# A change to a kernel

A Trainium2 kernel in raw Bass. Each change is traced through the code before it is run; then its result is given, and at the end why.

## The inputs

From the reference program:

~~~python
kernel_name = 'mk_gnn_resnorm_d4_gnn_r8_40c523'
~~~

The reference program's inputs, by name, type and shape:

~~~text
x: float32 [6250, 96]
src: int32 [106250]
dst: int32 [106250]
edge_attr_96: float32 [106250, 96]
edge_weight: float32 [106250]
L0_gnn_Wq: float32 [96, 96]
L0_gnn_bq: float32 [96]
L0_gnn_Wk: float32 [96, 96]
L0_gnn_bk: float32 [96]
L0_gnn_We: float32 [96, 96]
L0_gnn_be: float32 [96]
L0_gnn_Wv: float32 [96, 96]
L0_gnn_bv: float32 [96]
L1_gnn_W_self1: float32 [96, 96]
L1_gnn_W_neigh1: float32 [96, 96]
L1_gnn_W_pool: float32 [96, 96]
L1_gnn_b_pool: float32 [96]
L1_gnn_W_self2: float32 [96, 96]
L1_gnn_W_neigh2: float32 [96, 96]
L1_gnn_g1: float32 [96]
L1_gnn_beta1: float32 [96]
L1_gnn_g2: float32 [96]
L1_gnn_beta2: float32 [96]
L2_gnn_weight: float32 [96, 96]
L2_gnn_bias: float32 [96]
L3_gnn_W: float32 [96, 96]
L3_gnn_bias: float32 [96]
L3_gnn_gamma: float32 [96]
L3_gnn_beta: float32 [96]
~~~

## The kernel

This version passes the check below. Parts that the changes do not touch are left out, as marked.

~~~python
from contextlib import ExitStack
import concourse.bass as bass
from concourse import mybir
P = 128
TQ = 4
QE = TQ * P
GQ = 4
GP = GQ // 2
GT = GQ * TQ
CT = 5
CN = CT * P
CB = 2
HEADS = 8
RJ = 8
PARTS = 3
# ... lines 16 to 24 left out
def node_tiles(n):
    body = CT * CB * P
# ... lines 27 to 31 left out
        self.sem, self.base = sem, base
def wait(eng, signal, value):
    if not isinstance(value, int) or value > 0:
        eng.wait_ge(signal.sem, value + signal.base)
def groups(eng, body, n):
    body(0, n == 1)
    if n > 2:
        with eng.Fori(1, n - 1) as i:
# ... lines 40 to 45 stand in the diff
    def did(self, ins):
        ins.then_inc(self.sem, 1)
        self.n += 1
    def settle(self, pinned=False):
        self.eng.wait_ge(self.sem, self.base + self.n)
        if pinned:
            self.eng.sem_inc(self.pin, 1)
def gnn_kernel(nc, N, E, dims, a):
    F = dims["F"]
    NT, ET = node_tiles(N), edge_tiles(E)
    NP, EP = NT * P, ET * P
    NQ, NG = ET // TQ, ET // GT
    NCH, NB = NT // CT, NT // CT // CB
    RP = ET // RJ
    D = F // HEADS
    KV, AGG, PAIR = 2 * F, F + HEADS, 2 * F
    HALF = CN // 2
    assert RP <= P and F % 32 == 0 and F + 1 <= P and NG >= 3 and NB >= 3 and N + P <= NP
    ctx = ExitStack()
    with ctx:
        def sb(name, shape, dt=F32):
            return ctx.enter_context(nc.sbuf_tensor(name, shape, dt))
        def sem(name):
            return ctx.enter_context(nc.semaphore(name))
# ... lines 70 to 80 left out
        ident = sb("ident", [P, P])
# ... lines 82 to 86 left out
        x_nodes = sb("x_nodes", [P, NT, F])
# ... lines 88 to 94 left out
        wide = sb("wide", [P, 2, NP])
        w_qkv = sb("w_qkv", [F + 1, 3 * F])
        w_e = sb("w_e", [F + 1, F])
        w_pool = sb("w_pool", [F + 1, F])
        w_s1 = sb("w_s1", [F, F])
        w_s2 = sb("w_s2", [F, F])
        w_n1 = sb("w_n1", [F, F])
        w_n2 = sb("w_n2", [F, F])
        w_2 = sb("w_2", [F + 1, F])
        w_3 = sb("w_3", [F, F])
# ... lines 105 to 108 left out
        attr = sb("attr", [F + 1, GQ, QE])
# ... lines 110 to 123 left out
        got = sb("got", [P, CB, CT, KV])
        table = sb("table", [P, CB, CT, KV])
        q_parts = [got[:, b].bitcast(BF16)[:, :, 0:PARTS * F] for b in range(CB)]
        z_inv = sb("z_inv", [P, CT, HEADS])
        h_a = sb("h_a", [P, CT, F])
        h_b = sb("h_b", [P, CT, F])
        x_new = sb("x_new", [P, CB, CT, F])
        stats = sb("stats", [P, CT, BN_DIM])
        mean_var = sb("mean_var", [P, CT, 2])
# ... lines 133 to 138 stand in the diff
        count = sb("count", [P, NT])
        running = sb("running", [P, NT])
        degree = sb("degree", [P, 8, NT])
        last_edge = sb("last_edge", [P, 4, NT], I32)
        eps_z = sb("eps_z", [P, 1])
        has_in, no_in, r_mean, c_in, c_out, deg_in, tmp_a, tmp_b = (degree[:, n, :] for n in range(8))
        row_of_node = last_edge[:, 3, :]
        bank = [ctx.enter_context(nc.psum_tensor(f"bank{n}", [P, 512], F32)) for n in range(8)]
# ... lines 147 to 156 left out
        def five(b):
            return b[:, 0:CT * F].rearrange("p (j f) -> p j f", j=CT)
# ... lines 159 to 161 left out
        pin = sem("pin")
# ... lines 163 to 165 left out
        s_first = sem("s_first")
        s_src = sem("s_src")
        s_weights = sem("s_weights")
# ... lines 169 to 175 stand in the diff
        src_step = sem("src_step")
        deg_step = Signal(sem("deg_step"), 0)
        deg_ready = sem("deg_ready")
        deg_root = sem("deg_root")
        deg_done = sem("deg_done")
        bn_step = Signal(sem("bn_step"), 0)
# ... lines 182 to 222 left out
        class Phase:
            def __init__(self, n):
                def two(name, total, steps):
                    return shared(name, n, [NB * total * m for m in steps], CB)
                def one(name, steps):
                    return shared(name, n, [NCH * m for m in steps])
# ... lines 229 to 239 stand in the diff
        passes = [Pass(n) for n in range(4)]
        phases = {name: Phase(n) for n, name in enumerate(range(6))}
# ... lines 242 to 248 stand in the diff
        def pair_rows(t, g):
            return t.rearrange("(g p j) w -> g p (j w)", p=P, j=2 * TQ)[bass.ds(g, 1)].rearrange("o p w -> (o p) w")
        def pair_row(t, g):
            return t.rearrange("(g h) e -> g (h e)", h=2)[bass.ds(g, 1), :]
        def load_window(eng, q, k, j):
            start = eng.value_load(starts[0:1, bass.ds(q * TQ + j, 1)], min_val=0, max_val=NP - P)
            eng.dma_start(q_win[:, k, j, :], q_table[bass.ds(start, P), :]).then_inc(passes[0].win_in[k].sem, 16)
        def edge_pass_sp(sp, n):
            s = passes[n]
            width = (AGG, PAIR, F, F)[n]
            def load_idx(g, h):
                sp.dma_start(src_idx[:, 2 * h:2 * h + 2, :], a["src_cols"][bass.ds(g * 2, 2)].rearrange("q p t -> p q t")).then_inc(s.idx_in[h].sem, 16)
# ... lines 261 to 266 left out
            def load_attr(g, h):
                sp.dma_start(attr[0:F, 2 * h:2 * h + 2, :], a["attr_cols"][:, bass.ds(g * (2 * QE), 2 * QE)]).then_inc(s.attr_in[h].sem, 16)
# ... lines 269 to 271 left out
            if n == 0:
                sp.wait_ge(s_first, 16)
                sp.wait_ge(rows_out, 48)
                for b in range(CB):
                    wait(sp, phases[0].chunk_out[b], 32 * NB)
# ... lines 277 to 287 left out
            def body(i, last):
                for h in range(GP):
                    g = i * GP + h
                    if not last:
                        for m in range(2):
                            wait(sp, s.rows_in[2 * h + m], (i + 1) * 16 * TQ)
                        load_idx(g + GP, h)
                        if n == 0:
                            wait(sp, s.q_done, (g + 1) * 2)
                            sp.sem_inc(held_sp, 1)
                            load_attr(g + GP, h)
                            load_windows(g + GP, h, 0, WIN_SP)
                        wait(sp, s.same_done, (g + 1) * 2)
                        sp.sem_inc(held_sp, 1)
                        load_rank(g + GP, h)
                        if n == 0:
                            load_windows(g + GP, h, 1, WIN_SP)
                        if n == 1:
                            wait(sp, s.scan_done, (g + 1) * 2)
                            sp.sem_inc(held_sp, 1)
                            load_keep(g + GP, h)
                    wait(sp, s.copied, (g + 1) * 2 * TQ)
                    if not last:
                        sp.sem_inc(held_sp, 1)
                        load_carry(g + GP, h)
                    if n == 1:
                        wait(sp, s.max_copied, (g + 1) * 2)
                    sp.dma_start(pair_rows(sums[n], g), out_rows[:, 2 * h:2 * h + 2, :, 0:width].rearrange("p k j w -> p (k j) w")).then_inc(s.out[h].sem, 16)
            groups(sp, body, NG)
        def node_phase_sp(sp, n, index, out_table, width):
            ph = phases[n]
            def load(c, b):
                sp.dma_start(node_idx[:, b, :], index[:, bass.ds(c * CT, CT)]).then_inc(ph.node_idx_in[b].sem, 16)
# ... lines 321 to 323 left out
            def body(i, last):
                for b in range(CB):
                    c = i * CB + b
                    if index is not None and not last:
# ... lines 328 to 336 stand in the diff
                groups(sp, body, NB)
        @block.sync
        def _(sp):
# ... lines 340 to 343 left out
            for m, (w, b) in enumerate((("L0_gnn_Wq", "L0_gnn_bq"), ("L0_gnn_Wk", "L0_gnn_bk"),
# ... lines 345 to 365 left out
            def load_x(c, b):
                sp.dma_start(h_cols[0:F, b, :], a["x_cols"][:, bass.ds(c * CN, CN)]).then_inc(ph.node_idx_in[b].sem, 16)
# ... lines 368 to 373 left out
            sp.dma_start(x_nodes[:], a["x_nodes"]).then_inc(s_nodes, 16)
# ... lines 375 to 377 left out
            def qkv_out(i, last):
                for b in range(CB):
                    c = i * CB + b
                    wait(sp, ph.x_done, c + 1)
# ... lines 382 to 401 left out
        def edge_pass_pool(pool, n):
# ... lines 403 to 414 left out
            def body(i, last):
                for k in range(GQ):
                    wait(pool, s.idx_in[k // 2], (i + 2) * 16)
                    if n == 0:
                        wait(pool, s.msg_done, i * GQ + k + 1)
                    else:
                        wait(pool, s.agg_done, (i * GQ + k + 1) * TQ)
                    pool.sem_inc(held, 1)
                    quad_gather(k)
            groups(pool, body, NG - 1)
        def node_phase_pool(pool, n, width):
# ... lines 426 to 429 left out
            def body(i, last):
                for b in range(CB):
                    wait(pool, ph.node_idx_in[b], (i + 1) * 16)
                    wait(pool, ph.used, i * CB + b - 1)
                    pool.sem_inc(held, 1)
                    for t in range(CT):
                        gather(pool, got[:, b, t, 0:width], sums[at], node_idx[:, b, t:t + 1], ph.got_in[b].sem)
            groups(pool, body, NB)
        @block.gpsimd
        def _(pool):
            pool.memset(ident[:], 0.0).then_inc(made_steps, 1)
# ... lines 441 to 457 left out
        def _(pe):
# ... lines 459 to 462 left out
            def qkv(i, last):
                for b in range(CB):
# ... lines 465 to 467 left out
                    for t in range(CT):
                        mm = pe.matmul(bank[t][:, 0:3 * F], h_cols[:, b, t * P:(t + 1) * P], w_qkv[:], start=True, stop=True)
                    mm.then_inc(ph.pe.sem, 1)
            groups(pe, qkv, NB)
# ... lines 472 to 478 stand in the diff
                if n == 0:
                    wait(pe, s.msg_done, q + 1)
                wait(pe, s.carry_in[k // 2], (i + 1) * 16)
# ... lines 482 to 495 left out
            def count_nodes(s, q, k):
                wait(pe, s.hot_done, q + 1)
                for j in range(TQ):
                    mm = pe.matmul(hist, hot_lo[:, k % 2, j, :], hot_hi[:, k % 2, j, :], start=False, stop=False, skip_group_check=True)
                mm.then_inc(s.hist_done.sem, 1)
            s0 = passes[0]
            clear_counts()
            def factors(q, i, k, j):
# ... lines 504 to 509 left out
                for m in range(PARTS):
                    mm = pe.matmul(quad(bank[2 + k % 2], F)[:, j, :], pick[:, k % 2, j * P:(j + 1) * P],
                                   q_win[:, k, j, m * F:(m + 1) * F], start=(m == 0), stop=(m == PARTS - 1))
                if j == TQ - 1:
                    mm.then_inc(s0.q_done.sem, 1)
# ... lines 515 to 528 left out
            groups(pe, attention, NG)
# ... lines 530 to 533 left out
            pe.matmul(bank[6][:, NT:2 * NT], ones[:], deg_in, start=True, stop=True).then_inc(deg_sums, 1)
            def turn(b0, src, ph_sem=None):
                for t in range(CT):
# ... lines 537 to 556 stand in the diff
                for k in range(GQ):
                    q = i * GQ + k
                    wait(pe, s1.rows_in[k], (i + 1) * 16 * TQ)
                    wait(pe, s1.scan_done, q - 1)
                    for j in range(TQ):
                        tr = pe.transpose(bank[k % 2][0:F, j * P:(j + 1) * P], rows[:, k, j, F:PAIR], ident[:])
                    tr.then_inc(s1.turn_done.sem, 1)
# ... lines 564 to 566 left out
                    wait(pe, s1.max_copied, q - 1)
                    for j in range(TQ):
                        tr = pe.transpose(quad(bank[2 + k % 2], F)[:, j, :], scanned[:, k % 2, j * P:(j + 1) * P], ident[0:F, 0:F])
# ... lines 570 to 598 stand in the diff
                s = passes[n]
                def body(i, last):
                    for k in range(GQ):
                        wait(pe, s.rows_in[k], (i + 1) * 16 * TQ)
                        aggregate(s, i * GQ + k, i, k, n)
# ... lines 604 to 626 stand in the diff
            ph = phases[0]
            def qkv(i, last):
                for b in range(CB):
                    c = i * CB + b
                    wait(act, ph.pe, c + 1)
                    wait(act, ph.used, c)
                    wait(act, ph.chunk_out[b], i * 32)
                    for t in range(CT):
                        act.mul(h_a[:, t, :], bank[t][:, 0:F], float(D) ** -0.5)
                    for t in range(CT):
                        cp = act.copy(table[:, b, t, :], bank[t][:, F:3 * F])
                    cp.then_inc(ph.act.sem, 1)
            groups(act, qkv, NB)
            def copy_tile(s, q, i, k, j, width):
# ... lines 641 to 643 left out
                act.copy(out_rows[:, k, j, 0:width], bank[4 + j % 2][:, 0:width]).then_inc(s.copied.sem, 1)
            s0 = passes[0]
            act.wait_ge(s_first, 16)
            def attention(i, last):
                for k in range(GQ):
# ... lines 649 to 655 left out
                    for j in range(TQ):
                        if behind:
                            copy_tile(s0, q - 1, pi, pk, j, AGG)
                        if j >= WIN_SP and not last:
                            wait(act, s0.q_done, q + 1)
                            load_window(act, q + GQ, k, j)
            groups(act, attention, NG)
            for j in range(TQ):
                copy_tile(s0, NQ - 1, NG - 1, GQ - 1, j, AGG)
# ... lines 665 to 692 stand in the diff
                    for k in range(GQ):
                        q = i * GQ + k
                        for j in range(TQ):
                            copy_tile(s, q, i, k, j, F)
                        if n == 1:
                            wait(act, s.back_done, q + 1)
                            act.copy(out_rows[:, k, :, F:PAIR], quad(bank[2 + k % 2], F)).then_inc(s.max_copied.sem, 1)
                groups(act, body, NG)
            plain(1)
            act.wait_ge(deg_ready, 2)
            act.activation(tmp_b, tmp_a, ACT.Sqrt).then_inc(deg_root, 1)
            ph = phases[2]
# ... lines 705 to 713 stand in the diff
            ph = phases[3]
            def nodes3(i, last):
                for b in range(CB):
                    c = i * CB + b
                    root(ph, c + 1)
                    wait(act, ph.x_done, c + 1)
                    act.copy(x_nodes[:, bass.ds(c * CT, CT), :], x_new[:, b]).then_inc(ph.act.sem, 1)
# ... lines 721 to 740 stand in the diff
                for b in range(CB):
                    for m in range(2):
                        root(ph, (i * CB + b) * 2 + m + 1)
            groups(act, nodes5, NB)
        @block.vector
        def _(dve):
# ... lines 747 to 751 left out
            dve.memset(attr[F:F + 1, :, :], 1.0).then_inc(ready, 1)
            dve.memset(h_cols[F:F + 1, :, :], 1.0).then_inc(ready, 1)
            dve.wait_ge(ready, 7)
            dve.wait_ge(made, 4)
            dve.sem_inc(pin, 1)
# ... lines 757 to 776 left out
            def split(i, last):
                for b in range(CB):
# ... lines 779 to 781 left out
                    wait(dve, ph.chunk_out[b], i * 32)
                    part = [q_parts[b][:, :, m * F:(m + 1) * F] for m in range(PARTS)]
                    st.did(dve.tensor_copy(part[0], h_a[:]))
                    st.settle()
                    st.did(dve.tensor_tensor(h_b[:], h_a[:], part[0], ALU.subtract))
                    st.settle()
                    st.did(dve.tensor_copy(part[1], h_b[:]))
                    st.settle()
                    st.did(dve.tensor_tensor(h_b[:], h_b[:], part[1], ALU.subtract))
                    st.settle()
                    st.did(dve.tensor_copy(part[2], h_b[:]))
                    st.settle()
# ... lines 794 to 800 stand in the diff
            cp.then_inc(ranked, 1)
            dve.wait_ge(s_src, 32)
# ... lines 803 to 808 left out
            for part in (src_lo, src_hi, dst_lo, dst_hi):
                dve.tensor_copy(part[:], part[:].bitcast(I32)).then_inc(src_step, 1)
            dve.wait_ge(src_step, 8)
            dve.wait_ge(ranked, 1)
            def same_runs(s, q, i, k, n):
                wait(dve, s.agg_done, (q - 1) * TQ)
                for j in range(TQ):
                    at = bass.ds(q * TQ + j, 1)
                    mine, theirs = rank_col[:, at], rank_row[:, k, j * P:(j + 1) * P]
                    if n == 3:
                        ins = dve.tensor_scalar(same[:, k % 2, j, :], theirs, mine, weight_col[:, at], ALU.is_equal, ALU.mult)
                    else:
                        ins = dve.tensor_scalar(same[:, k % 2, j, :], theirs, mine, None, ALU.is_equal)
                ins.then_inc(s.same_done.sem, 1)
            def one_hot(s, q, k, lo, hi):
                wait(dve, s.hist_done, q - 1)
                for j in range(TQ):
                    at = bass.ds(q * TQ + j, 1)
                    dve.tensor_scalar(hot_lo[:, k % 2, j, :], iota_row[:], lo[:, at], None, ALU.is_equal)
                    ins = dve.tensor_scalar(hot_hi[:, k % 2, j, :], iota_row[:, 0:NT], hi[:, at], None, ALU.is_equal)
                ins.then_inc(s.hot_done.sem, 1)
# ... lines 830 to 834 left out
            def attention(i, last):
                for k in range(GQ):
# ... lines 837 to 841 left out
                    dve.tensor_tensor(prod[:], quad(bank[2 + k % 2], F), rows[:, k, :, 0:F], ALU.mult).then_inc(s0.prod_step.sem, 1)
                    wait(dve, s0.prod_step, q + 1)
                    dve.tensor_tensor(prod[:], quad(bank[k % 2], F), prod[:], ALU.mult).then_inc(s0.prod_done.sem, 1)
                    wait(dve, s0.prod_done, q + 1)
                    dve.tensor_reduce(score[:], prod[:].rearrange("p j (h d) -> p j h d", h=HEADS), AX_X, ALU.add).then_inc(s0.score_step.sem, 1)
# ... lines 847 to 888 left out
            dve.sem_inc(deg_ready, 1)
# ... lines 890 to 896 left out
            dve.sem_inc(last_found, 1)
            def per_tile(t, c):
                return t[:, bass.ds(c * CT, CT)].rearrange("p (t o) -> p t o", o=1).to_broadcast([P, CT, F])
            def layer_norm(st, ph, out, src, rounds):
                for t in range(CT):
                    ins = dve.bn_stats(stats[:, t, :], src[:, t, :])
                st.did(ins)
                st.settle(True)
                for t in range(CT):
                    ins = dve.bn_aggr(mean_var[:, t, :], stats[:, t, :])
                st.did(ins)
                st.settle()
                dve.sem_inc(ph.var_done.sem, 1)
                wait(dve, ph.dev_done, rounds)
                st.did(dve.reciprocal(rdev[:], dev[:]))
                st.settle()
                for t in range(CT):
                    ins = dve.tensor_scalar(out[:, t, :], src[:, t, :], mean_var[:, t, 0:1], rdev[:, t:t + 1], ALU.subtract, ALU.mult)
                return ins
            ph = phases[1]
            def nodes1(i, last):
                for b in range(CB):
                    c = i * CB + b
                    st = Steps(dve, ph.dve, c * 7, pin)
                    wait(dve, ph.got_in[b], (i + 1) * 16 * CT)
                    st.did(dve.tensor_scalar(z_inv[:], got[:, b, :, F:AGG], 1e-6, None, ALU.add))
                    st.settle()
                    st.did(dve.reciprocal(z_inv[:], z_inv[:]))
                    st.settle()
                    st.did(dve.tensor_tensor(z_inv[:], z_inv[:], per_tile(has_in, c)[:, :, 0:HEADS], ALU.mult))
                    st.settle()
                    st.did(dve.tensor_tensor(h_a[:].rearrange("p t (h d) -> p t h d", h=HEADS),
                                             got[:, b, :, 0:F].rearrange("p t (h d) -> p t h d", h=HEADS),
                                             z_inv[:].rearrange("p t (h o) -> p t h o", o=1).to_broadcast([P, CT, HEADS, D]), ALU.mult))
# ... lines 931 to 937 stand in the diff
            groups(dve, lambda i, last: nodes1(i, last), NB)
            s1 = passes[1]
            def sage(i, last):
                for k in range(GQ):
# ... lines 942 to 949 left out
                    dve.tensor_tensor_scan(scanned[:, k % 2, :], keep_row[:, k, :], bank[k % 2][0:F, :],
                                           0.0 if first else scanned[:, (k - 1) % 2, QE - 1:QE],
                                           ALU.mult, ALU.max).then_inc(s1.scan_done.sem, 1)
                    one_hot(s1, q, k, src_lo, src_hi)
            groups(dve, sage, NG)
            wait(dve, s1.hist_done, NQ)
            dve.tensor_scalar(tmp_a, bank[7][:, 0:NT], 1.0, None, ALU.max).then_inc(deg_ready, 1)
            dve.wait_ge(deg_ready, 2)
            dve.sem_inc(deg_done, 1)
# ... lines 959 to 989 stand in the diff
            for m in range(2):
                ins = dve.bn_aggr(bn_mv[:, m, :], bn_stat[:, m, 0:halves, :].rearrange("p c s -> p (c s)"))
            st.did(ins)
            st.settle()
            dve.sem_inc(bn_ready, 1)
            dve.wait_ge(bn_root, 1)
            st.did(dve.reciprocal(bn_a[:, 2:4], bn_a[:, 0:2]))
            st.settle()
            st.did(dve.tensor_tensor(bn_a[:, 2:4], bn_a[:, 2:4], bn_par[:, 0:2], ALU.mult))
            st.settle()
            st.did(dve.tensor_tensor(bn_a[:, 4:6], bn_mv[:, :, 0], bn_a[:, 2:4], ALU.mult))
            st.settle()
            st.did(dve.tensor_tensor(bn_a[:, 4:6], bn_par[:, 2:4], bn_a[:, 4:6], ALU.subtract))
            st.settle()
# ... lines 1004 to 1031 stand in the diff
                    for k in range(GQ):
                        wait(dve, s.rank_in[k // 2], (i + 1) * 16)
                        same_runs(s, i * GQ + k, i, k, n)
# ... lines 1035 to 1061 stand in the diff
                return row_par[:, m:m + 1, :].to_broadcast([P, CT, F])
            def nodes5(i, last):
                for b in range(CB):
                    c = i * CB + b
                    st = Steps(dve, ph.dve, c * 11, pin)
                    wait(dve, ph.x_done, c)
                    wait(dve, ph.got_in[b], (i + 1) * 16 * CT)
                    st.did(dve.tensor_tensor(h_a[:], got[:, b, :, 0:F], per_tile(has_in, c), ALU.mult))
                    st.settle()
                    dve.tensor_tensor(h_a[:], h_a[:], over_tiles(0), ALU.add).then_inc(ph.used.sem, 1)
                    wait(dve, ph.used, c + 1)
# ... lines 1073 to 1080 left out
                    wait(dve, ph.chunk_out[b], i * 16)
                    layer_norm(st, ph, table[:, b, :, 0:F], h_a, c * 2 + 2).then_inc(ph.x_done.sem, 1)
# ... lines 1083 to 1088 left out
def laid_out(inputs):
    import numpy as np
    x = np.asarray(inputs["x"])
    src, dst = np.asarray(inputs["src"]), np.asarray(inputs["dst"])
    attr, weight = np.asarray(inputs["edge_attr_96"]), np.asarray(inputs["edge_weight"])
# ... lines 1094 to 1102 left out
    before = np.full((et * P,), -1, dst.dtype)
# ... lines 1104 to 1117 left out
def kernel(**inputs):
# ... lines 1119 to 1127 left out
    got = _run(nc, [{"in_" + name: v for name, v in arrays.items()}], core_ids=[0]).results[0]["out"]
    return got.transpose(1, 0, 2).reshape(nt * P, f)[:n]
~~~

## The check

Each version is built for the chip and then run in the instruction-level simulator with its race detector on. The run must end, and the outputs must be finite and agree with the reference within bounds. A version can fail by a data race, a semaphore race, a deadlock, NaN or inf, wrong values, a read of memory that it has not written, or a refusal by the build. The simulator fills memory that was never written with NaN and refuses most reads of bytes that still belong to an earlier tile.

## Change 1, to the kernel above

~~~diff
--- before.py
+++ after.py
@@ -40,6 +40,15 @@
             body(i, False)
     if n > 1:
         body(n - 1, True)
+def staged(eng, front, back, n):
+    def body(i, last):
+        for b in range(CB):
+            c = i * CB + b
+            front(c, b, i)
+            if not isinstance(c, int) or c > 0:
+                back(c - 1, (b - 1) % CB, i if b else i - 1)
+    groups(eng, body, n)
+    back(n * CB - 1, CB - 1, n - 1)
 class Steps:
     def __init__(self, eng, signal, base, pin):
         self.eng, self.sem, self.base, self.n, self.pin = eng, signal.sem, base + signal.base, 0, pin
@@ -133,6 +142,7 @@
         dev = sb("dev", [P, CT])
         rdev = sb("rdev", [P, CT])
         h_cols = sb("h_cols", [F + 1, 2, CN])
+        cols = [h_cols[:, 0, :], h_cols[:, 1, :]] + [attr[:].rearrange("f k e -> f (k e)")[:, m * CN:(m + 1) * CN] for m in range(2)]
         bn_stat = sb("bn_stat", [F, 2, NCH * 2, BN_DIM])
         bn_mv = sb("bn_mv", [F, 2, 2])
         bn_a = sb("bn_a", [F, 8])
@@ -169,7 +179,7 @@
         s_nodes = sem("s_nodes")
         prep = Signal(sem("prep"), 0)
         rows_out = sem("rows_out")
-        turned = sem("turned")
+        ranks_turned = sem("ranks_turned")
         last_found = sem("last_found")
         ranked = sem("ranked")
         deg_sums = sem("deg_sums")
@@ -229,11 +239,20 @@
                 self.node_idx_in = two("node_idx_in", 16,         (1, 1, 1, 0, 1, 1))
                 self.got_in = two("got_in", 16 * CT,              (0, 1, 1, 0, 1, 1))
                 self.chunk_out = two("chunk_out", 16,             (2, 1, 0, 1, 1, 1))
-                self.dve = one("dve",                             (5, 7, 0, 6, 6, 11))
+                self.dve = one("dve",                             (5, 7, 0, 4, 4, 11))
+                self.dve_cols = one("dve_cols",                   (0, 0, 0, 2, 2, 0))
                 self.used = one("used",                           (1, 1, 1, 1, 1, 1))
                 self.x_done = one("x_done",                       (1, 1, 1, 1, 1, 1))
-                self.pe = one("pe",                               (1, 2, 2, 1, 4, 0))
-                self.act = one("act",                             (1, 7, 1, 1, 4, 0))
+                self.pe = one("pe",                               (1, 0, 0, 1, 0, 0))
+                self.act = one("act",                             (1, 0, 0, 1, 0, 0))
+                self.turned = one("turned",                       (0, 1, 1, 0, 1, 0))
+                self.cols = one("cols",                           (0, 1, 1, 0, 1, 0))
+                self.mult = one("mult",                           (0, 1, 1, 0, 1, 0))
+                self.turned_x = one("turned_x",                   (0, 0, 0, 0, 1, 0))
+                self.cols_x = one("cols_x",                       (0, 0, 0, 0, 1, 0))
+                self.mult_x = one("mult_x",                       (0, 0, 0, 0, 1, 0))
+                self.kept = one("kept",                           (0, 1, 0, 0, 1, 0))
+                self.table_done = one("table_done",               (0, 1, 0, 0, 1, 0))
                 self.h_done = one("h_done",                       (0, 0, 1, 1, 1, 0))
                 self.var_done = one("var_done",                   (0, 1, 0, 1, 1, 2))
                 self.dev_done = one("dev_done",                   (0, 1, 0, 1, 1, 2))
@@ -242,7 +261,6 @@
         W_LOADS = 6 + 6 + 5 + 4 + 3
         PREP = 9
         WIN_SP = 2
-        ACT_STEPS = {1: 7, 4: 4}
         block = ctx.enter_context(nc.Block())
         def rows_of(t, c):
             return t.rearrange("(t p) w -> p t w", p=P)[:, bass.ds(c * CT, CT), :]
@@ -328,9 +346,7 @@
                         wait(sp, ph.got_in[b], (i + 1) * 16 * CT)
                         load(c + CB, b)
                     if out_table is not None:
-                        wait(sp, ph.x_done, c + 1)
-                        if n in (1, 4):
-                            wait(sp, ph.act, (c + 1) * ACT_STEPS[n])
+                        wait(sp, ph.table_done if n in (1, 4) else ph.x_done, c + 1)
                         dst = out_table[:, bass.ds(c * CT, CT), :] if n == 5 else rows_of(out_table, c)
                         sp.dma_start(dst, table[:, b, :, 0:width]).then_inc(ph.chunk_out[b].sem, 16)
             if index is not None or out_table is not None:
@@ -472,7 +488,7 @@
             wait(pe, prep, PREP)
             for j in range(RJ):
                 tr = pe.transpose(bank[5 + j // 4][:, (j % 4) * P:(j % 4) * P + RP], rank_f[:, j * P:(j + 1) * P], ident[0:RP, 0:RP])
-            tr.then_inc(turned, 1)
+            tr.then_inc(ranks_turned, 1)
             def aggregate(s, q, i, k, n, between=None):
                 width = AGG if n == 0 else F
                 wait(pe, s.same_done, q + 1)
@@ -537,20 +553,20 @@
                     tr = pe.transpose(bank[b0 + t // 4][0:F, (t % 4) * P:(t % 4 + 1) * P], src[:, t, :], ident[:])
                 return tr
             ph = phases[1]
-            def nodes1(i, last):
-                for b in range(CB):
-                    c = i * CB + b
-                    wait(pe, ph.x_done, c + 1)
-                    wait(pe, ph.act, c * 7)
-                    turn(0, x_new[:, b]).then_inc(ph.pe.sem, 1)
-                    wait(pe, ph.act, c * 7 + 2)
-                    for t in range(CT):
-                        pe.matmul(five(bank[2])[:, t, :], h_cols[:, 0, t * P:(t + 1) * P], w_pool[:], start=True, stop=True)
-                    for m, w in enumerate((w_s1, w_s2)):
-                        for h in range(2):
-                            mm = pe.matmul(bank[3 + 2 * m + h][0:F, 0:HALF], w[:], h_cols[0:F, 0, h * HALF:(h + 1) * HALF], start=True, stop=True)
-                    mm.then_inc(ph.pe.sem, 1)
-            groups(pe, nodes1, NB)
+            def turn1(c, b, i):
+                wait(pe, ph.x_done, c + 1)
+                wait(pe, ph.cols, c)
+                turn(0, x_new[:, b]).then_inc(ph.turned.sem, 1)
+            def products1(c, b, i):
+                wait(pe, ph.cols, c + 1)
+                wait(pe, ph.table_done, c)
+                for t in range(CT):
+                    pe.matmul(five(bank[2])[:, t, :], cols[b][:, t * P:(t + 1) * P], w_pool[:], start=True, stop=True)
+                for m, w in enumerate((w_s1, w_s2)):
+                    for h in range(2):
+                        mm = pe.matmul(bank[3 + 2 * m + h][0:F, 0:HALF], w[:], cols[b][0:F, h * HALF:(h + 1) * HALF], start=True, stop=True)
+                mm.then_inc(ph.mult.sem, 1)
+            staged(pe, turn1, products1, NB)
             s1 = passes[1]
             clear_counts()
             def sage(i, last):
@@ -570,29 +586,28 @@
                     tr.then_inc(s1.back_done.sem, 1)
             groups(pe, sage, NG)
             ph = phases[2]
-            def nodes2(i, last):
+            def turn2(c, b, i):
+                wait(pe, ph.h_done, c + 1)
+                wait(pe, ph.cols, c)
+                turn(0, h_a)
+                turn(2, h_b).then_inc(ph.turned.sem, 1)
+            def products2(c, b, i):
+                wait(pe, ph.cols, c + 1)
+                wait(pe, ph.x_done, c)
+                for m, w in enumerate((w_n1, w_n2)):
+                    for h in range(2):
+                        mm = pe.matmul(bank[4 + 2 * m + h][0:F, 0:HALF], w[:], cols[2 * b + m][0:F, h * HALF:(h + 1) * HALF], start=True, stop=True)
+                mm.then_inc(ph.mult.sem, 1)
+            pe.wait_ge(deg_done, 1)
+            staged(pe, turn2, products2, NB)
+            ph = phases[3]
+            def nodes3(i, last):
                 for b in range(CB):
                     c = i * CB + b
                     wait(pe, ph.h_done, c + 1)
-                    wait(pe, ph.act, c)
-                    turn(0, h_a)
-                    turn(2, h_b).then_inc(ph.pe.sem, 1)
-                    wait(pe, ph.act, c + 1)
-                    wait(pe, ph.x_done, c)
-                    for m, w in enumerate((w_n1, w_n2)):
-                        for h in range(2):
-                            mm = pe.matmul(bank[4 + 2 * m + h][0:F, 0:HALF], w[:], h_cols[0:F, m, h * HALF:(h + 1) * HALF], start=True, stop=True)
-                    mm.then_inc(ph.pe.sem, 1)
-            pe.wait_ge(deg_done, 1)
-            groups(pe, nodes2, NB)
-            ph = phases[3]
-            def nodes3(i, last):
-                for b in range(CB):
-                    c = i * CB + b
-                    wait(pe, ph.h_done, c + 1)
-                    wait(pe, ph.used, c)
+                    wait(pe, ph.used, c - 1)
                     for t in range(CT):
-                        tr = pe.transpose(five(bank[0])[:, t, :], h_cols[0:F, 0, t * P:(t + 1) * P], ident[0:F, 0:F])
+                        tr = pe.transpose(five(bank[b])[:, t, :], cols[b][0:F, t * P:(t + 1) * P], ident[0:F, 0:F])
                     tr.then_inc(ph.pe.sem, 1)
             groups(pe, nodes3, NB)
             def plain(n):
@@ -604,23 +619,25 @@
                 groups(pe, body, NG)
             plain(2)
             ph = phases[4]
-            def nodes4(i, last):
-                for b in range(CB):
-                    c = i * CB + b
-                    wait(pe, ph.h_done, c + 1)
-                    wait(pe, ph.act, c * 4)
-                    turn(0, h_a).then_inc(ph.pe.sem, 1)
-                    wait(pe, ph.act, c * 4 + 1)
-                    for t in range(CT):
-                        mm = pe.matmul(five(bank[2])[:, t, :], h_cols[:, 0, t * P:(t + 1) * P], w_2[:], start=True, stop=True)
-                    mm.then_inc(ph.pe.sem, 1)
-                    wait(pe, ph.x_done, c + 1)
-                    turn(4, x_new[:, b]).then_inc(ph.pe.sem, 1)
-                    wait(pe, ph.act, c * 4 + 3)
-                    for t in range(CT):
-                        mm = pe.matmul(five(bank[3])[:, t, :], h_cols[0:F, 1, t * P:(t + 1) * P], w_3[:], start=True, stop=True)
-                    mm.then_inc(ph.pe.sem, 1)
-            groups(pe, nodes4, NB)
+            def products4(c, b, i):
+                wait(pe, ph.h_done, c + 1)
+                wait(pe, ph.cols, c)
+                turn(0, h_a).then_inc(ph.turned.sem, 1)
+                wait(pe, ph.cols, c + 1)
+                wait(pe, ph.x_done, c - 1)
+                for t in range(CT):
+                    mm = pe.matmul(five(bank[2 + b])[:, t, :], cols[0][:, t * P:(t + 1) * P], w_2[:], start=True, stop=True)
+                mm.then_inc(ph.mult.sem, 1)
+            def products4_x(c, b, i):
+                wait(pe, ph.x_done, c + 1)
+                wait(pe, ph.cols_x, c)
+                turn(4, x_new[:, b]).then_inc(ph.turned_x.sem, 1)
+                wait(pe, ph.cols_x, c + 1)
+                wait(pe, ph.table_done, c)
+                for t in range(CT):
+                    mm = pe.matmul(five(bank[6])[:, t, :], cols[1][0:F, t * P:(t + 1) * P], w_3[:], start=True, stop=True)
+                mm.then_inc(ph.mult_x.sem, 1)
+            staged(pe, products4, products4_x, NB)
             plain(3)
         @block.scalar
         def _(act):
@@ -665,28 +682,29 @@
             def root(ph, c):
                 wait(act, ph.var_done, c)
                 act.activation(dev[:], mean_var[:, :, 1], ACT.Sqrt, bias=eps_z[:, 0:1]).then_inc(ph.dev_done.sem, 1)
-            def columns(b0, dst, m):
-                act.copy(dst[0:F, m, 0:4 * P], bank[b0][0:F, :])
-                return act.copy(dst[0:F, m, 4 * P:CN], bank[b0 + 1][0:F, 0:P])
+            def columns(b0, dst):
+                act.copy(dst[0:F, 0:4 * P], bank[b0][0:F, :])
+                return act.copy(dst[0:F, 4 * P:CN], bank[b0 + 1][0:F, 0:P])
             act.wait_ge(deg_ready, 1)
             act.activation(tmp_b, tmp_a, ACT.Sqrt).then_inc(deg_root, 1)
             ph = phases[1]
-            def nodes1(i, last):
-                for b in range(CB):
-                    c = i * CB + b
-                    root(ph, c + 1)
-                    wait(act, ph.x_done, c + 1)
-                    wait(act, ph.chunk_out[b], i * 16)
-                    act.copy(x_nodes[:, bass.ds(c * CT, CT), :], x_new[:, b]).then_inc(ph.act.sem, 1)
-                    wait(act, ph.pe, c * 2 + 1)
-                    columns(0, h_cols, 0).then_inc(ph.act.sem, 1)
-                    act.copy(table[:, b, :, 0:F], x_new[:, b])
-                    wait(act, ph.pe, c * 2 + 2)
-                    act.activation(table[:, b, :, F:PAIR], five(bank[2]), ACT.Relu).then_inc(ph.act.sem, 1)
-                    for m in range(2):
-                        for h in range(2):
-                            act.copy(wide[0:F, m, bass.ds(c * CN + h * HALF, HALF)], bank[3 + 2 * m + h][0:F, 0:HALF]).then_inc(ph.act.sem, 1)
-            groups(act, nodes1, NB)
+            def keep1(c, b, i):
+                root(ph, c + 1)
+                wait(act, ph.x_done, c + 1)
+                wait(act, ph.chunk_out[b], i * 16)
+                act.copy(table[:, b, :, 0:F], x_new[:, b])
+                act.copy(x_nodes[:, bass.ds(c * CT, CT), :], x_new[:, b]).then_inc(ph.kept.sem, 1)
+                wait(act, ph.turned, c + 1)
+                wait(act, ph.mult, c - 1)
+                columns(0, cols[b]).then_inc(ph.cols.sem, 1)
+            def out1(c, b, i):
+                wait(act, ph.mult, c + 1)
+                act.activation(table[:, b, :, F:PAIR], five(bank[2]), ACT.Relu)
+                for m in range(2):
+                    for h in range(2):
+                        cp = act.copy(wide[0:F, m, bass.ds(c * CN + h * HALF, HALF)], bank[3 + 2 * m + h][0:F, 0:HALF])
+                cp.then_inc(ph.table_done.sem, 1)
+            staged(act, keep1, out1, NB)
             def plain(n):
                 s = passes[n]
                 def body(i, last):
@@ -705,9 +723,10 @@
             def nodes2(i, last):
                 for b in range(CB):
                     c = i * CB + b
-                    wait(act, ph.pe, c * 2 + 1)
-                    columns(0, h_cols, 0)
-                    columns(2, h_cols, 1).then_inc(ph.act.sem, 1)
+                    wait(act, ph.turned, c + 1)
+                    wait(act, ph.mult, c - 1)
+                    columns(0, cols[2 * b])
+                    columns(2, cols[2 * b + 1]).then_inc(ph.cols.sem, 1)
             groups(act, nodes2, NB)
             act.wait_ge(bn_ready, 1)
             act.activation(bn_a[:, 0:2], bn_mv[:, :, 1], ACT.Sqrt, bias=eps_z[0:F, 0:1]).then_inc(bn_root, 1)
@@ -721,20 +740,20 @@
             groups(act, nodes3, NB)
             plain(2)
             ph = phases[4]
-            def nodes4(i, last):
-                for b in range(CB):
-                    c = i * CB + b
-                    wait(act, ph.pe, c * 4 + 1)
-                    columns(0, h_cols, 0).then_inc(ph.act.sem, 1)
-                    root(ph, c + 1)
-                    wait(act, ph.x_done, c + 1)
-                    act.copy(x_nodes[:, bass.ds(c * CT, CT), :], x_new[:, b]).then_inc(ph.act.sem, 1)
-                    wait(act, ph.pe, c * 4 + 3)
-                    columns(4, h_cols, 1).then_inc(ph.act.sem, 1)
-                    wait(act, ph.pe, c * 4 + 4)
-                    wait(act, ph.chunk_out[b], i * 16)
-                    act.copy(table[:, b, :, 0:F], five(bank[3])).then_inc(ph.act.sem, 1)
-            groups(act, nodes4, NB)
+            def columns4(c, b, i):
+                wait(act, ph.turned, c + 1)
+                wait(act, ph.mult, c)
+                columns(0, cols[0]).then_inc(ph.cols.sem, 1)
+            def out4(c, b, i):
+                root(ph, c + 1)
+                wait(act, ph.x_done, c + 1)
+                act.copy(x_nodes[:, bass.ds(c * CT, CT), :], x_new[:, b]).then_inc(ph.kept.sem, 1)
+                wait(act, ph.turned_x, c + 1)
+                columns(4, cols[1]).then_inc(ph.cols_x.sem, 1)
+                wait(act, ph.mult_x, c + 1)
+                wait(act, ph.chunk_out[b], i * 16)
+                act.copy(table[:, b, :, 0:F], five(bank[6])).then_inc(ph.table_done.sem, 1)
+            staged(act, columns4, out4, NB)
             plain(3)
             ph = phases[5]
             def nodes5(i, last):
@@ -794,7 +813,7 @@
                     dve.sem_inc(ph.used.sem, 1)
                     dve.sem_inc(ph.x_done.sem, 1)
             groups(dve, split, NB)
-            dve.wait_ge(turned, 1)
+            dve.wait_ge(ranks_turned, 1)
             by_j = rank_col[:].rearrange("p (r j) -> p j r", j=RJ)
             for j in range(RJ):
                 cp = dve.tensor_copy(by_j[:, j, :], bank[5 + j // 4][:, (j % 4) * P:(j % 4) * P + RP])
@@ -931,7 +950,8 @@
                     st.settle()
                     dve.tensor_tensor(h_b[:], h_a[:], x_nodes[:, bass.ds(c * CT, CT), :], ALU.add).then_inc(ph.used.sem, 1)
                     wait(dve, ph.used, c + 1)
-                    wait(dve, ph.act, (c - 1) * 7)
+                    wait(dve, ph.kept, c - 1)
+                    wait(dve, ph.turned, c - 1)
                     layer_norm(st, ph, x_new[:, b], h_b, c + 1).then_inc(ph.x_done.sem, 1)
                     assert st.n == 7
             dve.wait_ge(s_nodes, 32)
@@ -959,31 +979,30 @@
             dve.wait_ge(deg_root, 2)
             dve.reciprocal(c_out, tmp_b).then_inc(deg_done, 1)
             ph = phases[2]
-            def nodes2(i, last):
-                for b in range(CB):
-                    c = i * CB + b
-                    wait(dve, ph.got_in[b], (i + 1) * 16 * CT)
-                    wait(dve, ph.pe, (c - 1) * 2 + 1)
-                    dve.tensor_tensor(h_a[:], got[:, b, :, 0:F], per_tile(r_mean, c), ALU.mult)
-                    dve.tensor_tensor(h_b[:], got[:, b, :, F:PAIR], per_tile(has_in, c), ALU.mult).then_inc(ph.h_done.sem, 1)
-                    wait(dve, ph.h_done, c + 1)
-                    dve.sem_inc(ph.used.sem, 1)
-                    wait(dve, ph.pe, c * 2 + 2)
-                    for m in range(2):
-                        for h in range(2):
-                            part = wide[0:F, m, bass.ds(c * CN + h * HALF, HALF)]
-                            ins = dve.tensor_tensor(part, bank[4 + 2 * m + h][0:F, 0:HALF], part, ALU.add)
-                    ins.then_inc(ph.x_done.sem, 1)
-                    wait(dve, ph.x_done, c + 1)
-                    for m in range(2):
-                        for h in range(2):
-                            valid = min(HALF, N - (c * CN + h * HALF)) if last else HALF
-                            if valid > 0:
-                                ins = dve.bn_stats(bn_stat[:, m, bass.ds(c * 2 + h, 1), :].rearrange("p o s -> p (o s)"),
-                                                   wide[0:F, m, bass.ds(c * CN + h * HALF, valid)])
-                    if last:
-                        ins.then_inc(bn_step.sem, 1)
-            groups(dve, nodes2, NB)
+            def means(c, b, i):
+                wait(dve, ph.got_in[b], (i + 1) * 16 * CT)
+                wait(dve, ph.turned, c)
+                dve.tensor_tensor(h_a[:], got[:, b, :, 0:F], per_tile(r_mean, c), ALU.mult)
+                dve.tensor_tensor(h_b[:], got[:, b, :, F:PAIR], per_tile(has_in, c), ALU.mult).then_inc(ph.h_done.sem, 1)
+                wait(dve, ph.h_done, c + 1)
+                dve.sem_inc(ph.used.sem, 1)
+            def add2(c, b, i):
+                wait(dve, ph.mult, c + 1)
+                for m in range(2):
+                    for h in range(2):
+                        part = wide[0:F, m, bass.ds(c * CN + h * HALF, HALF)]
+                        ins = dve.tensor_tensor(part, bank[4 + 2 * m + h][0:F, 0:HALF], part, ALU.add)
+                ins.then_inc(ph.x_done.sem, 1)
+                wait(dve, ph.x_done, c + 1)
+                for m in range(2):
+                    for h in range(2):
+                        valid = min(HALF, N - (c * CN + h * HALF)) if isinstance(c, int) else HALF
+                        if valid > 0:
+                            ins = dve.bn_stats(bn_stat[:, m, bass.ds(c * 2 + h, 1), :].rearrange("p o s -> p (o s)"),
+                                               wide[0:F, m, bass.ds(c * CN + h * HALF, valid)])
+                if isinstance(c, int) and c >= NCH - CB:
+                    ins.then_inc(bn_step.sem, 1)
+            staged(dve, means, add2, NB)
             halves = -(-N // HALF)
             st = Steps(dve, bn_step, CB, pin)
             st.settle()
@@ -1004,28 +1023,29 @@
             st.did(dve.tensor_tensor(bn_a[:, 6:7], bn_a[:, 4:5], bn_a[:, 5:6], ALU.add))
             st.settle()
             ph = phases[3]
-            def nodes3(i, last):
-                for b in range(CB):
-                    c = i * CB + b
-                    st = Steps(dve, ph.dve, c * 6, pin)
-                    cols = h_cols[0:F, 0, :]
-                    wait(dve, ph.pe, c)
-                    st.did(dve.tensor_scalar(cols, wide[0:F, 0, bass.ds(c * CN, CN)], bn_a[:, 2:3], bn_a[:, 6:7], ALU.mult, ALU.add))
-                    st.settle()
-                    st.did(dve.scalar_tensor_tensor(out=cols, in0=wide[0:F, 1, bass.ds(c * CN, CN)], scalar=bn_a[:, 3:4], in1=cols, op0=ALU.mult, op1=ALU.add))
-                    st.settle()
-                    dve.scalar_tensor_tensor(out=cols, in0=cols, scalar=0.01, in1=cols, op0=ALU.mult, op1=ALU.max).then_inc(ph.h_done.sem, 1)
-                    wait(dve, ph.pe, c + 1)
-                    dve.tensor_tensor(h_b[:], five(bank[0]), x_nodes[:, bass.ds(c * CT, CT), :], ALU.add).then_inc(ph.used.sem, 1)
-                    wait(dve, ph.used, c + 1)
-                    wait(dve, ph.act, c - 1)
-                    st.did(layer_norm(st, ph, x_new[:, b], h_b, c + 1))
-                    st.settle()
-                    wait(dve, ph.chunk_out[b], i * 16)
-                    dve.tensor_tensor(table[:, b, :, 0:F], x_new[:, b], per_tile(c_out, c), ALU.mult).then_inc(ph.x_done.sem, 1)
-                    assert st.n == 6
+            def activate(c, b, i):
+                st = Steps(dve, ph.dve_cols, c * 2, pin)
+                part = cols[b][0:F, :]
+                wait(dve, ph.pe, c - 1)
+                st.did(dve.tensor_scalar(part, wide[0:F, 0, bass.ds(c * CN, CN)], bn_a[:, 2:3], bn_a[:, 6:7], ALU.mult, ALU.add))
+                st.settle()
+                st.did(dve.scalar_tensor_tensor(out=part, in0=wide[0:F, 1, bass.ds(c * CN, CN)], scalar=bn_a[:, 3:4], in1=part, op0=ALU.mult, op1=ALU.add))
+                st.settle()
+                dve.scalar_tensor_tensor(out=part, in0=part, scalar=0.01, in1=part, op0=ALU.mult, op1=ALU.max).then_inc(ph.h_done.sem, 1)
+                assert st.n == 2
+            def norm3(c, b, i):
+                st = Steps(dve, ph.dve, c * 4, pin)
+                wait(dve, ph.pe, c + 1)
+                dve.tensor_tensor(h_b[:], five(bank[b]), x_nodes[:, bass.ds(c * CT, CT), :], ALU.add).then_inc(ph.used.sem, 1)
+                wait(dve, ph.used, c + 1)
+                wait(dve, ph.act, c - 1)
+                st.did(layer_norm(st, ph, x_new[:, b], h_b, c + 1))
+                st.settle()
+                wait(dve, ph.chunk_out[b], i * 16)
+                dve.tensor_tensor(table[:, b, :, 0:F], x_new[:, b], per_tile(c_out, c), ALU.mult).then_inc(ph.x_done.sem, 1)
+                assert st.n == 4
             dve.wait_ge(deg_done, 2)
-            groups(dve, nodes3, NB)
+            staged(dve, activate, norm3, NB)
             def plain(n):
                 s = passes[n]
                 def body(i, last):
@@ -1035,27 +1055,30 @@
                 groups(dve, body, NG)
             plain(2)
             ph = phases[4]
-            def nodes4(i, last):
-                for b in range(CB):
-                    c = i * CB + b
-                    st = Steps(dve, ph.dve, c * 6, pin)
-                    wait(dve, ph.got_in[b], (i + 1) * 16 * CT)
-                    wait(dve, ph.pe, (c - 1) * 4 + 1)
-                    wait(dve, ph.x_done, c)
-                    here = x_nodes[:, bass.ds(c * CT, CT), :]
-                    st.did(dve.tensor_tensor(h_b[:], got[:, b, :, 0:F], per_tile(c_in, c), ALU.mult))
-                    st.did(dve.tensor_tensor(h_a[:], here, per_tile(no_in, c), ALU.mult))
-                    st.settle()
-                    dve.tensor_tensor(h_a[:], h_a[:], h_b[:], ALU.add).then_inc(ph.h_done.sem, 1)
-                    wait(dve, ph.h_done, c + 1)
-                    dve.sem_inc(ph.used.sem, 1)
-                    wait(dve, ph.pe, c * 4 + 2)
-                    st.did(dve.tensor_tensor(h_b[:], five(bank[2]), here, ALU.add))
-                    st.settle()
-                    wait(dve, ph.act, (c - 1) * 4)
-                    layer_norm(st, ph, x_new[:, b], h_b, c + 1).then_inc(ph.x_done.sem, 1)
-                    assert st.n == 6
-            groups(dve, nodes4, NB)
+            def sums4(c, b, i):
+                st = Steps(dve, ph.dve_cols, c * 2, pin)
+                wait(dve, ph.got_in[b], (i + 1) * 16 * CT)
+                wait(dve, ph.turned, c)
+                wait(dve, ph.x_done, c - 1)
+                here = x_nodes[:, bass.ds(c * CT, CT), :]
+                st.did(dve.tensor_tensor(h_b[:], got[:, b, :, 0:F], per_tile(c_in, c), ALU.mult))
+                st.did(dve.tensor_tensor(h_a[:], here, per_tile(no_in, c), ALU.mult))
+                st.settle()
+                dve.tensor_tensor(h_a[:], h_a[:], h_b[:], ALU.add).then_inc(ph.h_done.sem, 1)
+                wait(dve, ph.h_done, c + 1)
+                dve.sem_inc(ph.used.sem, 1)
+                assert st.n == 2
+            def norm4(c, b, i):
+                st = Steps(dve, ph.dve, c * 4, pin)
+                wait(dve, ph.x_done, c)
+                wait(dve, ph.mult, c + 1)
+                st.did(dve.tensor_tensor(h_b[:], five(bank[2 + b]), x_nodes[:, bass.ds(c * CT, CT), :], ALU.add))
+                st.settle()
+                wait(dve, ph.kept, c - 1)
+                wait(dve, ph.turned_x, c - 1)
+                layer_norm(st, ph, x_new[:, b], h_b, c + 1).then_inc(ph.x_done.sem, 1)
+                assert st.n == 4
+            staged(dve, sums4, norm4, NB)
             plain(3)
             ph = phases[5]
             def over_tiles(m):
~~~

### Trace

1. The diff in order.
 - `staged(eng, front, back, n)`: runs `front(c)` then `back(c-1)`, with a final `back`.
 - `cols`: two halves of `h_cols`, plus two 640-wide views of `attr`.
 - Global `turned` becomes `ranks_turned` (PE increment, DVE wait).
 - `Phase`: `dve` and `pe`/`act` counts change; `dve_cols`, `turned`, `cols`, `mult`, `turned_x`, `cols_x`, `mult_x`, `kept`, `table_done` are added; `ACT_STEPS` goes.
 - SP: the table store waits on `table_done` (phases 1, 4) or `x_done`.
 - PE, ACT and DVE: phases 1 to 4 are pipelined over `cols`, `x_new`, `h_a`, `h_b`, `table`, `wide` and banks 0 to 7.

2. `staged` indices. Trip i=0: front(0); front(1), back(0,0,0). Middle trip i: front(2i), back(2i-1, 1, i-1); front(2i+1), back(2i, 0, i). The last trip ends with back(NCH-2), and the call after `groups` does back(NCH-1, 1, NB-1). Each chunk gets one front and one back, with the right parity and trip. In the Fori i is at least 1, so c-1 is at least 1.

3. `cols` space and contents. `attr` is [F+1, 4, 512], 2048 columns; the views end at 1280. Products with F+1 rows (`w_pool`, `w_2`) use `cols[0]` or `cols[1]`, whose row F comes from `dve.memset(h_cols[F:F + 1, :, :], 1.0)`. The attr views are used only as `[0:F]` in phase 2, written by `columns` first. Pass 0's attr readers on PE precede the phase 2 transposes, whose `turned` gates the ACT write.

4. Phase 1 counts. `keep1(c)` writes `cols[b]` after `mult >= c-1`, so products of c-2 have finished. `turn1(c)` writes banks 0 and 1 after `cols >= c`, so ACT's reads for c-1 are over. `products1` writes banks 2 to 6 after `table_done >= c`, which follows ACT's last copy for c-1. DVE overwrites `x_new[:, b]` after `kept` and `turned` reach c-1; both readers of c-2 are covered, the table copy preceding the `kept` copy on ACT's strict FIFO, as the Trainium skill's PSUM page states it.

5. Is the table covered in phase 1? `keep1` waits `chunk_out[b]` at i*16 before writing columns 0:F, and `out1` for the same chunk comes later on ACT. SP waits `table_done >= c+1`, raised by the last `wide` copy, behind both table writes. That replaces the old pair of waits.

6. Can phase 1 deadlock? PE: turn(0), turn(1) needs cols 1, products(0), turn(2) needs x_done 3 and cols 2, products(1). ACT: keep(0), keep(1) needs turned 2 and mult 0, out(0) needs mult 1, keep(2) needs chunk_out[0]=16, which follows out(0). DVE chunk 2 needs kept 1 and turned 1; chunk 3 needs 2 and 2. Each is supplied earlier, and products(0) does not depend on chunk 2.

7. Phase 2. `means(c)` overwrites `h_a` and `h_b` after `turned >= c`, whose increment is on the last transpose of `h_b`. ACT fills `cols[2b]` and `cols[2b+1]` after `mult >= c-1`. `products2` writes banks 4 to 7 after `x_done >= c`, so DVE's adds for c-1 have read them. Order: means(0), means(1) on turned 1, add2(0) on mult 1; PE reaches products(0) after turn(1) with cols 1. No cycle.

8. Does the batch-norm tail still count right? `isinstance(c, int)` now also bounds chunks 0 and NCH-3; `min(HALF, N - ...)` only gives a correct bound there. `bn_step` rises where c >= NCH-CB: at back(NCH-2) and back(NCH-1), two increments, matching `Steps(dve, bn_step, CB, pin)` with CB=2.

9. Phase 3. `activate(c)` writes `cols[b]` after `pe >= c-1`, so the transposes of c-2 are done; chunks 0 and 1 follow add2's `mult` wait for NCH. PE writes `bank[b]` after `used >= c-1`, so norm3(c-2) has read it. Step counts: `dve_cols` 2; `dve` is bn_stats, bn_aggr, reciprocal, final scale, 4. The two streams have separate semaphores, so interleaving activate(c+1) with norm3(c) cannot satisfy the wrong wait. `chunk_out[b]` receives i or i-1 as step 2 gives.

10. Phase 4 shares `h_b` between `sums4` and `norm4`. DVE order: sums(0), sums(1), norm(0), sums(2), norm(1). sums(2) waits `x_done >= 1`, so norm(0)'s last read of `h_b` is complete. norm(0) writes `h_b` after sums(1) has waited `h_done >= 2`, so its reader is done. `h_a` is released by `turned >= c`. `x_nodes` of c is read by both stages before ACT's copy, which waits `x_done >= c+1`.

11. Phase 4 banks. Banks 0, 1 wait `cols >= c`. `bank[2 + b]` waits `x_done >= c-1`, after norm4(c-2). Banks 4, 5 wait `cols_x >= c`, and bank 6 waits `table_done >= c`. `cols[0]` is rewritten after `mult >= c`; `cols[1]` in out4(c) follows out4(c-1)'s own `mult_x >= c`. `x_new[:, b]` waits `kept` and `turned_x` at c-1.

12. Phase 4 cycle search. norm4(1) needs `dev_done` from out4(1), which is after columns4(2), which needs turned 3, hence h_done 3. sums4(2) precedes norm4(1) on DVE and needs only turned 2 and x_done 1. out4(0) needs mult_x 1; PE runs products4_x(0) before products4(2). The chain advances.

13. Phase edges. Does the sage pass overwrite bank 2 while out1(NCH-1) reads it? PE has seen only table_done NCH-1, but sage waits `rows_in`, gathered from the stored table, and that store waits `table_done`; the gather's own start waits are left out. At phase 2, ACT's second `deg_root` follows `plain(1)` and DVE waits `deg_root, 2`, ordering x_nodes, wide and x_new. In phase 4, banks 4 and 5 follow `x_done`, which needs ACT's root after `plain(2)`.

14. Names and semaphores. The kernel-wide `turned` is renamed beside the new per-phase one, and removed `pe`/`act` counts have no printed user left in phases 1, 2 or 4. The semaphore total and `shared` lie in left-out lines; eight or so more cannot be totalled.

15. No fault follows from the printed lines. The riskiest new access is sums4 writing `h_b` while norm4 of an earlier chunk may still read it; `wait(dve, ph.x_done, c - 1)` closes it. The remaining doubt is unseen code around the phase edges. The forecast is that the version passes.

Verdict before the run: it passes the check (chance of passing: 86 in 100).

### Result

The version passed the check.

## Why change 1 passed

A near version failed with a data race:

~~~text
RaceCondition: Single-core race (core 0)
WRITE(h_b) without proper synchronization with prior op READ(h_b) which is DVE instruction #8089, but this WRITE is only synchronized with DVE instructions through #8088.
Prior Instruction I-9514 : DVE TensorScalarPtr wait:S[dve]>=196 out=[dt.float32@x_new_set:[[960, 128], [1, 96]]] in=[dt.float32@h_b_set:[[480, 128], [1, 96]], dt.float32@mean_var_set:[[10, 128], [1, 1]], dt.float32@rdev_set:[[5, 128], [1, 1]]] op0=AluOpType.subtract reverse0=False op1=AluOpType.mult reverse1=False apply_transpose=False is_tensor_scalar_addr=False is_scalar_tensor_tensor=False is_tensor_tensor_scan=False negate_second_output=False 
[cut]
~~~

From that version to this one:

~~~diff
--- before.py
+++ after.py
@@ -347,7 +347,5 @@
                         load(c + CB, b)
                     if out_table is not None:
-                        wait(sp, ph.x_done, c + 1)
-                        if n in (1, 4):
-                            wait(sp, ph.table_done, c + 1)
+                        wait(sp, ph.table_done if n in (1, 4) else ph.x_done, c + 1)
                         dst = out_table[:, bass.ds(c * CT, CT), :] if n == 5 else rows_of(out_table, c)
                         sp.dma_start(dst, table[:, b, :, 0:width]).then_inc(ph.chunk_out[b].sem, 16)
@@ -1073,4 +1071,5 @@
             def norm4(c, b, i):
                 st = Steps(dve, ph.dve, c * 4, pin)
+                wait(dve, ph.x_done, c)
                 wait(dve, ph.mult, c + 1)
                 st.did(dve.tensor_tensor(h_b[:], five(bank[2 + b]), x_nodes[:, bass.ds(c * CT, CT), :], ALU.add))
~~~

The place most likely to break is the end of phase 4. In `staged`, the last `back(n * CB - 1, CB - 1, n - 1)` has no `front` before it, so `norm4(NCH-1)` follows `norm4(NCH-2)` directly on DVE. Its first instruction writes `h_b`, which the five closing `tensor_scalar` instructions of the previous `layer_norm` may still read. Those reads are counted only on `x_done`.

For other chunks c ≥ 1, `sums4(c+1)` comes first and waits `x_done` ≥ c. In the tail, `wait(dve, ph.mult, c + 1)` does not help: PE issues `products4(NCH-1)` before `products4_x(NCH-2)`, having waited only `x_done` ≥ NCH-2.

The added `wait(dve, ph.x_done, c)` makes it NCH-1. The near version lacked it. Its message names a prior READ of `h_b` by a subtract/multiply into `x_new` with `mean_var` and `rdev`, with the WRITE synchronized one instruction short (#8088, not #8089). The writing instruction is not printed, but the added wait orders nothing new outside the tail, and with it the version passes, so the pair is the one in the tail. The SP hunk drops a redundant wait: `table_done` already follows `x_done` on ACT.

The rule comes from the message: a DVE overwrite must be ordered by a wait or an explicit drain after an earlier DVE read. `nodes4`, before the change, held `wait(dve, ph.x_done, c)` at the top of every chunk.

On a chip. No chip run of this version is shown, and a pass in the simulator leaves that open.

The trace in hindsight. The forecast was right. Step 10 decided it, but ran only "sums(0), sums(1), norm(0), sums(2), norm(1)" and never the tail that step 2 had written out. Step 15 then credits `wait(dve, ph.x_done, c - 1)` in `sums4`; that covers chunks with a following front, not `norm4(NCH-1)`, which rests on `wait(dve, ph.x_done, c)`.

Step 12 is false in "needs only turned 2 and x_done 1": `sums4(2)` also waits `got_in[0]` for 2 × 16 × 5 = 160. Its cycle argument still stands.

Steps 13 and 14 rested on left-out lines. The pass settles both doubts for the build and simulator: the gather's start and the semaphore total.

To carry over. When a loop is skewed into a front and a back stage, run the final back by hand: a wait that the back inherited from the next front is missing there, and a DVE overwrite of a buffer needs a wait that covers the earlier DVE read, or an explicit drain.
